# A change to a kernel

A Trainium2 kernel in raw Bass. Each change is traced through the code before it is run; then its result is given, and at the end why.

## The inputs

From the reference program:

~~~python
kernel_name = 'mk_gnn_resnorm_d1_gnn_r32_179265'
_drawn_inputs = setup_inputs
def setup_inputs(seed: int=0):
    np.random.seed(seed)
    _w = jnp.asarray
    def _rec_inputs():
        import jax
        import jax.numpy as jnp
        _gk = jax.random.key(seed)
        x = -0.0003713 + 1 * jax.random.normal(jax.random.fold_in(_gk, 1), (3125, 128), jnp.float32)
        src = jax.random.randint(jax.random.fold_in(_gk, 2), (50000,), 0, 3125, jnp.int32)
        dst = jax.random.randint(jax.random.fold_in(_gk, 3), (50000,), 0, 3125, jnp.int32)
        _o = jnp.argsort(dst, stable=True)
        src = src[_o]
        dst = dst[_o]
        return (x, src, dst)
    x, src, dst = _rec_inputs()
    def _L0_gnn_setup():
        import jax, jax.numpy as jnp
        import numpy as np
        N_NODES = 3125
        N_EDGES = 18750
        H = 128
        NUM_STEPS = 5
        key = jax.random.key(seed)
        ks = jax.random.split(key, 8)
        s = 0.05
        return {'x': jax.random.normal(ks[0], (N_NODES, H), dtype=jnp.float32), 'edge_index': jax.random.randint(ks[1], (2, N_EDGES), 0, N_NODES, dtype=jnp.int64), 'W_msg': jax.random.normal(ks[2], (H, H), dtype=jnp.float32) * s, 'b_msg': jax.random.normal(ks[3], (H,), dtype=jnp.float32) * s, 'W_ih': jax.random.normal(ks[4], (3 * H, H), dtype=jnp.float32) * s, 'W_hh': jax.random.normal(ks[5], (3 * H, H), dtype=jnp.float32) * s, 'b_ih': jax.random.normal(ks[6], (3 * H,), dtype=jnp.float32) * s, 'b_hh': jax.random.normal(ks[7], (3 * H,), dtype=jnp.float32) * s}
    _L0_gnn_all = _L0_gnn_setup()
    _L0_gnn_in = {k: v for k, v in _L0_gnn_all.items() if k in ('W_msg', 'b_msg', 'W_ih', 'W_hh', 'b_ih', 'b_hh')}
    del _L0_gnn_all
    return {'x': x, 'src': src, 'dst': dst, 'L0_gnn_W_msg': _L0_gnn_in['W_msg'], 'L0_gnn_b_msg': _L0_gnn_in['b_msg'], 'L0_gnn_W_ih': _L0_gnn_in['W_ih'], 'L0_gnn_W_hh': _L0_gnn_in['W_hh'], 'L0_gnn_b_ih': _L0_gnn_in['b_ih'], 'L0_gnn_b_hh': _L0_gnn_in['b_hh']}
def setup_inputs(seed=0):
    import zlib
    import numpy as np
    out = dict(_drawn_inputs(seed))
    spreads = {}
    factors = {}
    for name, (base, spread) in spreads.items():
        noise = np.random.default_rng([zlib.crc32(name.encode()), seed]).standard_normal(out[name].shape)
        drawn = base * np.exp(spread * noise) if base else spread * noise
        out[name] = jnp.asarray(drawn.astype(out[name].dtype))
    for name, factor in factors.items():
        out[name] = (out[name] * factor).astype(out[name].dtype)
    return out
~~~

## The kernel

This version passes the check below. Parts that the changes do not touch are left out, as marked.

~~~python
from contextlib import ExitStack
import concourse.bass as bass
from concourse import mybir
ALU = mybir.AluOpType
ACT = mybir.ActivationFunctionType
F32 = mybir.dt.float32
F32R = mybir.dt.float32r
F16 = mybir.dt.float16
BF16 = mybir.dt.bfloat16
I32 = mybir.dt.int32
U16 = mybir.dt.uint16
P = 128
H = 128
STEPS = 5
EPS = 1e-5
ROUND = 1.5 * 2.0 ** 23
GROUP = 16
RANGES = P // GROUP
WIN = 384
CHUNKS = WIN // P
REPEAT = 128
BANKS = 8
BANK = 512
PAIR = 2
LAG = 2
COUNT_BANKS = (6, 7)
RING = 3
SLOTS = 4
MIXED_SLOTS = 5
LINE = 32
R_BANK, Z_BANK, IN_BANK, HN_BANK = 0, 1, 2, 7
AGG_BANKS = (4, 5)
MSG_BANKS = (3, 6)
MIXED_BANK = 6
LEGS = (("upper", 0), ("lower", 0), ("upper", 1), ("mixed", 3), ("upper", 2), ("lower", 1), ("lower", 2))
ORDER = (0, 1, 2, 3, 4, 5, 6, 12, 7, 8, 9, 10, 11)
EARLY = 8
def gnn_kernel(nc, x, src, dst, w_msg, b_msg, w_ih, w_hh, b_ih, b_hh, out):
    N = x.shape[0]
    E = src.shape[0]
    KT = -(-N // P)
    GT = P // GROUP
    TAIL = N - (KT - 1) * P
    GLAST = -(-TAIL // GROUP)
    KLAST = GLAST * GROUP
    NG = (KT - 1) * GT + GLAST
    SETS = 2
    GS = NG // SETS
    RB = NG * GROUP // RANGES
    HB = RB // 2
    NP = RANGES * RB
    WORDS = NP // 2
    DR = 125
    DW = E // DR
    UNITS = -(-KT // 2)
    RW = 2 * WORDS // len(LEGS)
    BLOCKS = WORDS // RW
    REST = WORDS - BLOCKS * RW
    assert GS * SETS == NG and NP == NG * GROUP and NP >= N and DR * DW == E and 2 * REST == RW <= BANK
    assert (KT - 1) % 2 == 0 and 2 * BLOCKS == COUNT_BANKS[0] and 2 * KLAST == P and WIN > 2 * REPEAT
    with ExitStack() as ctx:
        def sb(name, shape, dt):
            return ctx.enter_context(nc.sbuf_tensor(name, shape, dt))
        def sem(name):
            return ctx.enter_context(nc.semaphore(name))
        def lines(size):
            return -(-size // LINE) * LINE
        TILE = WORDS * 4
        AT_PARTS = KT * TILE
        AT_S = AT_PARTS + KT * 2 * H * 4
        STAGE = 2 * GT * HB * 4
        ARENA = lines(nc.sbuf_base)
        def at(name, shape, dt, offset):
            return nc.alloc_sbuf_tensor_at(name, shape, dt, offset=ARENA + offset)
        top = [AT_S]
        def following(name, shape, dt):
            size = 2 if dt in (F16, BF16, U16) else 4
            for n in shape[1:]:
                size *= n
            tensor = at(name, shape, dt, top[0])
            top[0] += lines(size)
            return tensor
        A = at("A", [P, KT, WORDS], F32R, 0)
# ... lines 84 to 88 left out
        parts = at("parts", [P, KT, 2, H], F32R, AT_PARTS)
        parts_f32 = parts[:, :, :, :].rearrange("p k t h -> p (k t h)").bitcast(F32).rearrange(
            "p (k t h) -> p k t h", k=KT, t=2)
# ... lines 92 to 112 left out
        def work(name, n):
            tensor = at(name, [P, n], F32, where[0])
            where[0] += lines(n * 4)
            return tensor[:, :]
# ... lines 117 to 122 left out
        x_nodes = at("x_nodes", [P, KT, H], F32, 0)
        w_raw = at("w_raw", [P, 7, P], F32, KT * H * 4)
        edge_at = [lines(KT * H * 4 + 7 * P * 4)]
        def prep(name, n, dt):
            tensor = at(name, [P, n], dt, edge_at[0])
            edge_at[0] += lines(n * 4)
            return tensor[:, :]
        dst_rows = prep("dst_rows", DW, I32)
        below = prep("below", NG, F32)
        thr_row = prep("thr_row", NG, F32)
        row_of = prep("row_of", SETS * DW, I32).rearrange("p (s w) -> p s w", s=SETS)
        win_dst = prep("win_dst", SETS * WIN, I32).rearrange("p (s w) -> p s w", s=SETS)
        win_src = prep("win_src", SETS * WIN, I32).rearrange("p (s w) -> p s w", s=SETS)
        key = prep("key", SETS * WIN, F32).rearrange("p (s w) -> p s w", s=SETS)
        valid = prep("valid", SETS * WIN, F32).rearrange("p (s w) -> p s w", s=SETS)
        rng = prep("rng", SETS * WIN, F32).rearrange("p (s w) -> p s w", s=SETS)
        rowin = prep("rowin", SETS * WIN, F32).rearrange("p (s w) -> p s w", s=SETS)
        place_c, place_q, word_side = prep("place_c", WIN, I32), prep("place_q", WIN, I32), prep("word_side", WIN, F32)
        def gen(name, n, dt=F32):
            return prep(name, n, dt)
        g_msg = gen("g_msg", KT * H).rearrange("p (k h) -> p k h", k=KT)
        g_agg, g_iota, g_hot = gen("g_agg", NP), gen("g_iota", NP), gen("g_hot", NP)
        g_src, g_c, g_q = gen("g_src", DW, I32), gen("g_c", DW, I32), gen("g_q", DW, I32)
        g_row, g_last, g_edge, g_zero = gen("g_row", DW), gen("g_last", DW), gen("g_edge", H), gen("g_zero", P)
        g_index, g_idle = gen("g_index", 1, I32), gen("g_idle", 2)
        assert edge_at[0] <= (KT - 2) * TILE
        final = at("final", [P, KT, WORDS], F32, 0)
        y = final[:, :, 0:H]
        res = final[:, :, H:2 * H]
        stats = final[:, :, 2 * H:2 * H + 6]
        mv = final[:, :, 2 * H + 8:2 * H + 10]
# ... lines 154 to 156 left out
        arena = sb("arena", [P, (top[0] + ARENA - nc.sbuf_base + LINE) // 4], F32)
        hT = sb("hT", [P, NP], F32)
        ident = sb("ident", [P, P], F32)
        wT = sb("wT", [P, 7, P], F32)
        bmsg = sb("bmsg", [P, H], F32)
        small = sb("small", [P, 32], F32)
        assert arena is not None
        PS = ctx.enter_context(nc.psum_tensor("PS", [P, BANKS, BANK], F32))
# ... lines 165 to 170 left out
        before = small[0:GS, 13:15]
# ... lines 172 to 179 left out
        def span(flat, b):
            kind, i = LEGS[b]
            if kind == "mixed":
                return flat.rearrange("p (s w) -> p s w", s=2)[:, :, BLOCKS * RW:WORDS]
            lo = (WORDS if kind == "lower" else 0) + i * RW
            return flat[:, lo:lo + RW]
        def like(flat, b):
            return flat.rearrange("p (s w) -> p s w", s=2) if LEGS[b][0] == "mixed" else flat
        def leg_of(p):
            side, w = divmod(p, WORDS)
            return LEGS.index(("mixed", BLOCKS) if w >= BLOCKS * RW else (("upper", "lower")[side], w // RW))
        def updates_for(lo, hi):
            return 1 + max(leg_of(p) for p in range(lo, min(hi, NP)))
        dst_in, x_in, w_in, b_in = (sem(n) for n in ("dst_in", "x_in", "w_in", "b_in"))
# ... lines 194 to 205 left out
        h_ready, msg_made, msg32_ready, high_ready, parts_ready = (
            sem(n) for n in ("h_ready", "msg_made", "msg32_ready", "high_ready", "parts_ready"))
# ... lines 208 to 222 left out
        messages = nc.dram_tensor("messages", (N, H), F32, kind="Internal").ap()
        MU = -(-KT // 4)
        def by_place(nodes, tiles):
            whole = nodes[0:(KT - 1) * P, :].rearrange("(k q c) h -> q c k h", q=GT, c=GROUP)
            pairs = [(whole[q], tiles[q:P:GT, 0:KT - 1, :]) for q in range(GT)]
            for q in range(-(-TAIL // GROUP)):
                n = min(GROUP, TAIL - q * GROUP)
                first_node = (KT - 1) * P + q * GROUP
                pairs.append((nodes[first_node:first_node + n, :], tiles[q:q + GLAST * (n - 1) + 1:GLAST, KT - 1, :]))
            return pairs
        dst_2d = dst.rearrange("(a b) -> a b", b=DW)
        src_2d = src.rearrange("(a b) -> a b", b=DW)
        MOVES = GT + -(-TAIL // GROUP)
        def width(u):
            return min(2, KT - 2 * u)
        def groups(k):
            return GT if k < KT - 1 else GLAST
        def stores(k):
            return 16 * RANGES * (k // 2 + 1)
        def unit_needs(i):
            u = ORDER[i]
            return updates_for(2 * P * u, 2 * P * (u + 1))
        IN_FIRST = {2: (0,), 4: (1, 2), 6: (3, 4)}
        AT_PIECE = {6: (8, 9), 7: (10,), 8: (11,), 9: (12,)}
        AT_PIECE_FIRST = {1: (5,), 2: (6,), 3: (7,), 6: (8, 9), 7: (10,), 8: (11,), 9: (12,)}
        def late_units(t):
            return range(5 if t == 1 else EARLY, UNITS)
        PIECES = UNITS
        EXPANDED = tuple(b for b in range(len(LEGS)) if LEGS[b][0] != "upper")
        def piece(t, b, e):
            return ((t - 1) * len(EXPANDED) + EXPANDED.index(b)) * PIECES + e
        def slot_free(t, b, e):
            order, e_before = divmod(piece(t, b, e) - SLOTS, PIECES)
            if e_before == PIECES - 1:
                return agg_made, order // len(EXPANDED) * len(LEGS) + EXPANDED[order % len(EXPANDED)] + 1
            return ring_used, order * (PIECES - 1) + e_before + 1
        def tiles_of(e):
            return slice(2 * ORDER[e], 2 * ORDER[e] + width(ORDER[e]))
        def piece_out(t, b, e, lo=0, hi=RW):
            return ring[:, piece(t, b, e) % SLOTS, 0:width(ORDER[e]), lo:hi]
        QUADS = -(-KT // 4)
        IN_LEG = {4: (0,), 6: (1, 2)}
        AFTER = (3, 6, 4, 5)
        TURNS = (0, 1, 2) + AFTER
        def quad(g):
            return range(4 * g, min(4 * g + 4, KT)), (KLAST if 4 * g == KT - 1 else P)
        RES_ORDER = tuple(k for g in TURNS for k in quad(g)[0])
        LEAVING = tuple(k for k in RES_ORDER[4:] if k < KT - 1)
        def leave(k):
            return out[k * P:(k + 1) * P, :].rearrange("(q c) h -> c q h", q=GT, c=GROUP), res[:, k, :]
        def msg32(t, i):
            buffer = msg32_first[:, :, :, :] if t == 0 else msg32_later
            return buffer[:, (t * UNITS + i) % 2, :, :]
        def msg_bank(t, i):
            return MSG_BANKS[(t * UNITS + i) % 2]
        block = ctx.enter_context(nc.Block())
        @block.sync
        def _(sp):
            sp.dma_start(dst_rows[0:DR, :], dst_2d).then_inc(dst_in, 16)
            sp.wait_ge(tail_zeroed, 1)
            for nodes, places in by_place(x, x_nodes):
                sp.dma_start(places, nodes).then_inc(x_in, 16)
            sp.wait_ge(flag_set, 1)
            fast = sp.value_load(flag, min_val=0, max_val=1)
            with sp.If(fast == 1):
                for k in range(KT - 1):
                    sp.wait_ge(count_kept, GT * (k + 1))
                    for r in range(RANGES):
                        sp.dma_start(A_words[:, k, r * HB:(r + 1) * HB],
                                     stage[r * GROUP:(r + 1) * GROUP, k % 2, :, :]).then_inc(stored[k % 2], 16)
                sp.wait_ge(count_kept, NG)
                sp.wait_ge(spread_used, (KT - LAG) * BLOCKS)
                for r in range(RANGES):
                    sp.dma_start(A_words[0:KLAST, KT - 1, r * HB:(r + 1) * HB],
                                 stage[r * GROUP:(r + 1) * GROUP, 0, 0:GLAST, :]).then_inc(stored[0], 16)
                sp.wait_ge(stored[0], stores(KT - 1))
                sp.dma_start(A_words[KLAST:P, KT - 1, :], A_words[0:KLAST, KT - 1, :]).then_inc(doubled, 16)
                sp.wait_ge(agg_made, (STEPS - 2) * len(LEGS) + 2)
                sp.wait_ge(y_zeroed, 1)
                for nodes, places in by_place(x, y):
                    sp.dma_start(places, nodes).then_inc(x2_in, 16)
            with sp.Else():
                sp.dma_start(g_src[0:DR, :], src_2d).then_inc(gs_src_in, 16)
                with sp.Fori(0, STEPS) as t:
                    sp.wait_ge(gs_msg_kept, t * MU + (MU + 1))
                    for nodes, places in by_place(messages, g_msg):
                        sp.dma_start(nodes, places).then_inc(gs_msg_stored, 16)
                sp.wait_ge(gs_msg_stored, 16 * MOVES * STEPS + 16)
                sp.wait_ge(gs_gates_made, STEPS * RANGES)
                sp.wait_ge(y_zeroed, 1)
                for nodes, places in by_place(x, y):
                    sp.dma_start(places, nodes).then_inc(x2_in, 16)
            tiles, _ = quad(0)
            sp.wait_ge(res_made, len(tiles))
            whole = out[0:len(tiles) * P, :].rearrange("(k q c) h -> q c k h", q=GT, c=GROUP)
            for q in range(GT):
                sp.dma_start(whole[q], res[q:P:GT, 0:len(tiles), :]).then_inc(out_stored, 16)
            for k in LEAVING[0::2]:
                sp.wait_ge(res_made, RES_ORDER.index(k) + 1)
                sp.dma_start(*leave(k)).then_inc(out_stored, 16)
            sp.wait_ge(out_stored, 16 * (GT + len(LEAVING[0::2])))
        @block.gpsimd
        def _(pool):
            nc.gpsimd.memset(x_nodes[:, KT - 1, :], 0.0).then_inc(tail_zeroed, 1)
            nc.gpsimd.iota(thr_row[0:DR, :], pattern=[[GROUP, NG]], base=0, channel_multiplier=0,
                           allow_small_or_imprecise_dtypes=True)
            nc.gpsimd.iota(thr_part, pattern=[[GROUP * GS, SETS]], base=0, channel_multiplier=GROUP,
                           allow_small_or_imprecise_dtypes=True)
            nc.gpsimd.memset(ones, 1.0).then_inc(consts_made, 1)
            nc.gpsimd.memset(ident[:, :], 0.0).then_inc(zeroed, 1)
            pool.wait_ge(zeroed, 1)
            nc.gpsimd.affine_select(out=ident[:, :], in_=ident[:, :], compare_op=ALU.not_equal, fill=1.0,
                                    base=0, pattern=[[-1, P]], channel_multiplier=1).then_inc(consts_made, 1)
            nc.gpsimd.iota(iota_row, pattern=[[1, RB]], base=0, channel_multiplier=0,
                           allow_small_or_imprecise_dtypes=True)
            nc.gpsimd.iota(iota_key.rearrange("p m c -> p (m c)"), pattern=[[1, P], [0, PAIR * CHUNKS]], base=1,
                           channel_multiplier=0, allow_small_or_imprecise_dtypes=True)
            nc.gpsimd.memset(eps, EPS).then_inc(consts_made, 1)
            pool.wait_ge(rows_set, 1)
            for s in range(SETS):
                nc.gpsimd.indirect_dma_start(
                    out=row_of[0:GS, s, :], out_offset=None, in_=dst_2d,
                    in_offset=bass.IndirectOffsetOnAxis(ap=row_i[:, s:s + 1], axis=0)).then_inc(rows_in, 16)
            pool.wait_ge(starts_set, 1)
            for s in range(SETS):
                for data, to in ((dst_2d, win_dst), (src_2d, win_src)):
                    nc.gpsimd.indirect_dma_start(
                        out=to[0:GS, s, :], out_offset=None, in_=data,
                        in_offset=bass.IndirectOffsetOnAxis(ap=start_i[:, s:s + 1], axis=1)).then_inc(windows_in[s], 16)
            pool.wait_ge(flag_set, 1)
            fast = pool.value_load(flag, min_val=0, max_val=1)
            with pool.If(fast == 1):
                pool.wait_ge(counted, NG)
                for k in range(KT - 1):
                    if k == KT - 2:
                        pool.wait_ge(stored[k % 2], stores(k))
                    if k >= MIXED_SLOTS:
                        pool.wait_ge(mixed_used, k - MIXED_SLOTS + 1)
                    nc.gpsimd.tensor_copy(mixed[:, k % MIXED_SLOTS, REST:RW], A_low[:, k, BLOCKS * RW:WORDS]).then_inc(mixed_low, 1)
                k = KT - 1
                pool.wait_ge(stored[0], stores(k))
                pool.wait_ge(mixed_used, k - MIXED_SLOTS + 1)
                nc.gpsimd.tensor_copy(mixed[0:KLAST, k % MIXED_SLOTS, REST:RW],
                                      A_low[0:KLAST, k, BLOCKS * RW:WORDS]).then_inc(mixed_low, 1)
                pool.wait_ge(n_made, len(LEGS))
                pool.wait_ge(doubled, 16)
                for t in range(1, STEPS):
                    for b in EXPANDED:
                        for e in range(PIECES):
                            if t == STEPS - 1 and LEGS[b][0] == "mixed" and e == SLOTS:
                                pool.wait_ge(agg_made, (STEPS - 2) * len(LEGS) + 2)
                                nc.gpsimd.memset(y[:, KT - 1, :], 0.0).then_inc(y_zeroed, 1)
                            if piece(t, b, e) >= SLOTS:
                                pool.wait_ge(*slot_free(t, b, e))
                            lo = LEGS[b][1] * RW
                            if LEGS[b][0] == "mixed":
                                nc.gpsimd.tensor_copy(piece_out(t, b, e, REST, RW), A_low[:, tiles_of(e), lo:WORDS]).then_inc(ring_made, 1)
                            else:
                                nc.gpsimd.tensor_copy(piece_out(t, b, e), A_low[:, tiles_of(e), lo:lo + RW]).then_inc(ring_made, 1)
            with pool.Else():
                nc.gpsimd.iota(g_iota, pattern=[[1, NP]], base=0, channel_multiplier=0,
                               allow_small_or_imprecise_dtypes=True)
                nc.gpsimd.memset(g_zero, 0.0).then_inc(gs_consts, 1)
                def hold_wait(n):
                    pool.wait_ge(gs_idle, n)
                    nc.gpsimd.tensor_tensor(g_idle[:, 1:2], g_idle[:, 0:1], g_idle[:, 0:1], ALU.add).then_inc(gs_idle, 1)
                nc.gpsimd.memset(g_idle[:, 0:1], 0.0).then_inc(gs_idle, 1)
                with pool.Fori(0, STEPS) as t:
                    pool.wait_ge(gs_msg_stored, t * (16 * MOVES) + (16 * MOVES + 16))
                    hold_wait(t * (DW + 1) + 1)
                    with pool.Fori(0, DW) as e:
                        pool.wait_ge(gs_index, t * DW + (e + 1))
                        hold_wait(t * (DW + 1) + (e + 2))
                        nc.gpsimd.indirect_dma_start(
                            out=g_edge[0:DR, :], out_offset=None, in_=messages,
                            in_offset=bass.IndirectOffsetOnAxis(ap=g_index[0:DR, :], axis=0)).then_inc(gs_edges_in, 16)
                pool.wait_ge(gs_edges_in, 16 * DW * STEPS)
                pool.wait_ge(gs_gates_made, STEPS * RANGES)
                nc.gpsimd.memset(y[:, KT - 1, :], 0.0).then_inc(y_zeroed, 1)
            pool.wait_ge(res_made, RES_ORDER.index(KT - 1) + 1)
            for nodes, places in by_place(out, res)[GT:]:
                pool.dma_start(nodes, places).then_inc(tail_stored, 16)
            pool.wait_ge(tail_stored, 16 * (MOVES - GT))
        @block.tensor
        def _(pe):
            def message(t, i):
                u = ORDER[i]
                n_before = t * UNITS + i
                if t > 0:
                    pe.wait_ge(h_ready, (t - 1) * len(LEGS) + unit_needs(i))
                if n_before >= 2:
                    pe.wait_ge(msg32_ready, n_before - 1)
                for k in range(2 * u, 2 * u + width(u)):
                    for side in range(2 if k == KT - 1 else 1):
                        n = KLAST if k == KT - 1 else P
                        mm = pe.matmul(PS[side * n:(side + 1) * n, msg_bank(t, i), k % 2 * H:(k % 2 + 1) * H],
                                       hT[:, k * P:k * P + n], wT[:, 6, :], start=True, stop=True)
                mm.then_inc(msg_made, 1)
            def turn_back(g):
                tiles, n = quad(g)
                place = TURNS.index(g)
                if place >= 2:
                    pe.wait_ge(y_made, place - 1)
                for k in tiles:
                    mm = pe.transpose(PS[0:n, MSG_BANKS[place % 2], (k % 4) * P:(k % 4 + 1) * P],
                                      hT[:, k * P:k * P + n], ident[:, :])
                mm.then_inc(out_turned, 1)
            pe.wait_ge(consts_made, 1)
            pe.wait_ge(below_made, 1)
            for s in range(SETS):
                mm = pe.matmul(PS[0:GS, 0, s:s + 1], below[0:DR, s * GS:(s + 1) * GS], ones[0:DR, :],
                               start=True, stop=True)
            mm.then_inc(rows_counted, 1)
            pe.wait_ge(consts_made, 3)
            pe.wait_ge(w_in, 48)
            for g in range(7):
                mm = pe.transpose(PS[:, 6 + g // 4, (g % 4) * P:(g % 4 + 1) * P], w_raw[:, g, :], ident[:, :])
            mm.then_inc(w_turned, 1)
            pe.wait_ge(x_in, 16 * MOVES)
            for k in range(KT):
                b = k // 4
                if k % 4 == 0 and b >= 2:
                    pe.wait_ge(x_kept, b - 1)
                n = KLAST if k == KT - 1 else P
                mm = pe.transpose(PS[:, 4 + b % 2, (k % 4) * P:(k % 4) * P + n], x_nodes[0:n, k, :], ident[0:n, 0:n])
                if k % 4 == 3 or k == KT - 1:
                    mm.then_inc(x_turned, 1)
            pe.wait_ge(w_kept, 1)
            pe.wait_ge(x_kept, -(-KT // 4))
            for u in range(len(MSG_BANKS)):
                message(0, u)
            for s in range(SETS):
                pe.wait_ge(keys_made, s + 1)
                for a, t in enumerate((key, rowin)):
                    for c in range(CHUNKS):
                        mm = pe.transpose(PS[:, (0, 1, 4, 5)[2 * s + a], c * GS:(c + 1) * GS],
                                          t[0:GS, s, c * P:(c + 1) * P], ident[0:GS, 0:GS])
                mm.then_inc(keys_turned, 1)
            pe.wait_ge(matched_made, 1)
            for s in range(SETS):
                mm = pe.matmul(PS[0:1, 7, 0:1], matched[:, s:s + 1], ones[0:GS, :], start=(s == 0), stop=(s == 1))
            mm.then_inc(matched_summed, 1)
            for u in range(len(MSG_BANKS), UNITS):
                message(0, u)
            pe.wait_ge(flag_set, 1)
            fast = pe.value_load(flag, min_val=0, max_val=1)
            with pe.If(fast == 1):
                def count(g):
                    pe.wait_ge(hots_ready, g + 1)
                    if g >= 2:
                        pe.wait_ge(count_kept, g - 1)
                    for c in range(CHUNKS):
                        mm = pe.matmul(PS[:, COUNT_BANKS[g % 2], 0:RB], hot_key[:, g // PAIR % 2, :, g % PAIR * CHUNKS + c],
                                       hot_row[:, g % RING, c, :], start=(c == 0), stop=(c == CHUNKS - 1))
                    mm.then_inc(counted, 1)
                def both_parts(k, bank, moving, start=False, stop=False):
                    n = KLAST if k == KT - 1 else P
                    for part in range(2):
                        mm = pe.matmul(PS[:, bank, 0:RW], parts[0:n, k, part, :], moving[0:n],
                                       start=start and part == 0, stop=stop and part == 1, skip_group_check=True)
                    return mm
                def upper(k, j, stop=False):
                    return both_parts(k, j, A[:, k, j * RW:(j + 1) * RW], start=k == 0, stop=stop)
                def lower(k, j, buffer, stop=False):
                    return both_parts(k, BLOCKS + j, buffer[:, j, :], start=k == 0, stop=stop)
                def lower_now(k, j):
                    pe.wait_ge(spread_made, k * BLOCKS + j + 1)
                    lower(k, j, spread).then_inc(spread_used, 1)
                def mixed_now(k):
                    pe.wait_ge(mixed_low, k + 1)
                    pe.wait_ge(mixed_high, k + 1)
                    return both_parts(k, MIXED_BANK, mixed[:, k % MIXED_SLOTS, :], start=k == 0, stop=k == KT - 1)
                pe.wait_ge(parts_ready, UNITS)
                for k in range(KT):
                    for q in range(groups(k)):
# ... lines 498 to 523 left out
                for j in range(BLOCKS):
                    upper(KT - 1, j, stop=True).then_inc(first_made, 1)
                for j in range(BLOCKS):
                    pe.wait_ge(last_made, j + 1)
                    lower(KT - 1, j, spread_last, stop=True).then_inc(first_made, 1)
                mixed_now(KT - 1).then_inc(first_made, 1)
                def gates(t, b, units=()):
# ... lines 531 to 545 left out
                    for g, bank in enumerate((R_BANK, Z_BANK)):
                        pe.matmul(like(PS[:, bank, 0:RW], b), wT[:, 3 + g, :], hb, start=True, stop=False)
                        mm = pe.matmul(like(PS[:, bank, 0:RW], b), wT[:, g, :], gb, start=False, stop=True)
                    mm.then_inc(rz_made, 1)
                    for i in units:
                        message(t + 1, i)
                    if done:
                        pe.wait_ge(pre_ready, done)
                    pe.matmul(like(PS[:, HN_BANK, 0:RW], b), wT[:, 5, :], hb, start=True, stop=True)
                    pe.matmul(like(PS[:, IN_BANK, 0:RW], b), wT[:, 2, :], gb, start=True, stop=True).then_inc(n_made, 1)
                for b in range(len(LEGS)):
                    gates(0, b, IN_FIRST.get(b, ()))
                def product(t, b, e):
# ... lines 559 to 571 left out
                    if e == PIECES - 1:
                        mm.then_inc(agg_made, 1)
                    elif kind != "upper":
                        mm.then_inc(ring_used, 1)
                def step(t):
                    last = t == STEPS - 1
                    for b in range(len(LEGS)):
# ... lines 579 to 581 left out
                        for e in range(PIECES):
                            if b == 0:
                                for i in (AT_PIECE_FIRST if t == 1 else AT_PIECE).get(e, ()):
                                    message(t, i)
                                pe.wait_ge(parts_ready, t * UNITS + e + 1)
                            if b > 0 and e == PIECES // 2:
                                gates(t, b - 1)
# ... lines 589 to 602 left out
            with pe.Else():
                pe.wait_ge(gs_consts, 1)
                pe.wait_ge(h_ready, RANGES)
                with pe.Fori(0, STEPS) as t:
                    pe.wait_ge(h_ready, t * RANGES + RANGES)
                    for u in range(MU):
                        pe.wait_ge(gs_msg_kept, t * MU + (u + 1))
                        for k in range(4 * u, min(4 * u + 4, KT)):
                            n = KLAST if k == KT - 1 else P
                            mm = pe.matmul(PS[0:n, 0, (k % 4) * H:(k % 4 + 1) * H], hT[:, k * P:k * P + n], wT[:, 6, :],
                                           start=True, stop=True)
                        mm.then_inc(gs_msg_made, 1)
                    pe.wait_ge(gs_msg_kept, t * MU + (MU + 1))
                    for r in range(RANGES):
                        pe.matmul(PS[:, r, 0:RB], g_zero, g_iota[:, 0:RB], start=True, stop=False, skip_group_check=True)
                    with pe.Fori(0, DW) as e:
                        pe.wait_ge(gs_edges_in, t * (16 * DW) + e * 16 + 16)
                        pe.wait_ge(gs_hot, t * DW + (e + 1))
                        for r in range(RANGES):
                            mm = pe.matmul(PS[:, r, 0:RB], g_edge[0:DR, :], g_hot[0:DR, r * RB:(r + 1) * RB],
                                           start=False, stop=False, skip_group_check=True)
                        mm.then_inc(gs_used, 1)
                    for r in range(RANGES):
                        mm = pe.matmul(PS[:, r, 0:RB], g_zero, g_iota[:, 0:RB], start=False, stop=True,
                                       skip_group_check=True)
                    mm.then_inc(gs_summed, 1)
                    pe.wait_ge(gs_agg_kept, t + 1)
                    for b in range(RANGES):
# ... lines 631 to 635 left out
                        pe.matmul(PS[:, 4, 0:RB], wT[:, 5, :], hb, start=True, stop=True)
                        pe.matmul(PS[:, 5, 0:RB], wT[:, 2, :], gb, start=True, stop=True).then_inc(gs_gates_made, 1)
                pe.wait_ge(h_ready, STEPS * RANGES + RANGES)
                for g in TURNS:
                    turn_back(g)
        @block.scalar
        def _(act):
# ... lines 643 to 645 left out
            act.dma_start(bmsg[:, :], bass.AP(tensor=b_msg.tensor, offset=b_msg.offset,
                                              ap=[[0, P], [1, H]])).then_inc(b_in, 16)
            with nc.allow_non_contiguous_dma(reason="biases to partitions, 384 numbers each"):
                act.dma_start(bih, b_ih.rearrange("(g p) -> p g", p=P)).then_inc(b_in, 16)
                act.dma_start(bhh, b_hh.rearrange("(g p) -> p g", p=P)).then_inc(b_in, 16)
            act.wait_ge(w_turned, 1)
            nc.scalar.activation(wT[:, 0:4, :], PS[:, 6, :].rearrange("p (g h) -> p g h", g=4), ACT.Copy)
            nc.scalar.activation(wT[:, 4:7, :], PS[:, 7, 0:3 * P].rearrange("p (g h) -> p g h", g=3),
                                 ACT.Copy).then_inc(w_kept, 1)
            for b in range(-(-KT // 4)):
                n = min(4 * P, NP - 4 * b * P)
                act.wait_ge(x_turned, b + 1)
                nc.scalar.activation(hT[:, 4 * b * P:4 * b * P + n], PS[:, 4 + b % 2, 0:n],
                                     ACT.Copy).then_inc(x_kept, 1)
            def high_part(t, i):
                u = ORDER[i]
                act.wait_ge(msg32_ready, t * UNITS + i + 1)
                if width(u) == 2:
                    nc.scalar.activation(parts[:, 2 * u:2 * u + 2, 0, :], msg32(t, i), ACT.Copy).then_inc(high_ready, 1)
                else:
                    nc.scalar.activation(parts[0:KLAST, KT - 1, 0, :], msg32(t, i)[0:KLAST, 0, :], ACT.Copy)
                    nc.scalar.activation(parts[KLAST:P, KT - 1, 1, :], msg32(t, i)[KLAST:P, 0, :],
                                         ACT.Copy).then_inc(high_ready, 1)
            def deviation(quads):
                for g in quads:
                    tiles, n = quad(g)
                    a, z = tiles[0], tiles[-1] + 1
                    act.wait_ge(quad_made, TURNS.index(g) + 1)
                    last = nc.scalar.activation(std[0:n, a:z, 0], mv[0:n, a:z, 1], ACT.Sqrt, bias=eps[0:n, :])
                    last.then_inc(std_made, 1)
            def keep_slots(s):
                act.wait_ge(keys_turned, s + 1)
                nc.scalar.activation(
                    keyT[:, s * GS * CHUNKS:(s + 1) * GS * CHUNKS].rearrange("p (g c) -> p c g", c=CHUNKS),
                    PS[:, (0, 4)[s], 0:CHUNKS * GS].rearrange("p (c g) -> p c g", c=CHUNKS),
                    ACT.Copy).then_inc(slots_kept, 1)
                nc.scalar.activation(
                    rowT[s][:, :].rearrange("p (g c) -> p c g", c=CHUNKS),
                    PS[:, (1, 5)[s], 0:CHUNKS * GS].rearrange("p (c g) -> p c g", c=CHUNKS),
                    ACT.Copy).then_inc(slots_kept, 1)
            keep_slots(0)
            keep_slots(1)
            for i in range(UNITS):
                high_part(0, i)
            act.wait_ge(consts_made, 3)
            act.wait_ge(flag_set, 1)
            fast = act.value_load(flag, min_val=0, max_val=1)
            with act.If(fast == 1):
                def keep_count(k, q):
                    g = k * GT + q
                    act.wait_ge(counted, g + 1)
                    nc.scalar.activation(stage_high[:, k % 2, q, :], PS[:, COUNT_BANKS[g % 2], 0:HB], ACT.Copy)
                    nc.scalar.activation(stage_low[:, k % 2, q, :], PS[:, COUNT_BANKS[g % 2], HB:RB],
                                         ACT.Copy).then_inc(count_kept, 1)
                def spread_block(k, j):
                    if k:
                        act.wait_ge(spread_used, (k - 1) * BLOCKS + j + 1)
                    nc.scalar.activation(spread[:, j, :], A_low[:, k, j * RW:(j + 1) * RW],
                                         ACT.Copy).then_inc(spread_made, 1)
                for k in range(KT):
                    if k >= LAG:
# ... lines 707 to 713 left out
                for j in range(BLOCKS):
                    nc.scalar.activation(spread_last[0:KLAST, j, :], A_low[0:KLAST, KT - 1, j * RW:(j + 1) * RW],
                                         ACT.Copy).then_inc(last_made, 1)
                for bank in (0, 2, 3, 5):
                    act.wait_ge(first_made, bank + 1)
                    lo = bank * RW if bank < BLOCKS else WORDS + (bank - BLOCKS) * RW
                    nc.scalar.activation(first[:, lo:lo + RW], PS[:, bank, 0:RW], ACT.Copy).then_inc(kept_by_act, 1)
                def keep_agg(t, b):
                    done = (t - 1) * len(LEGS) + b
                    act.wait_ge(agg_made, done + 1)
                    act.wait_ge(n_made, done + len(LEGS))
                    nc.scalar.activation(agg, PS[:, AGG_BANKS[(t * len(LEGS) + b) % 2], 0:RW], ACT.Copy).then_inc(agg_kept, 1)
                def sigmoids(t, b):
                    done = t * len(LEGS) + b
                    act.wait_ge(rz_made, done + 1)
                    if done:
                        act.wait_ge(n_half, done)
                    nc.scalar.activation(gate_r, PS[:, R_BANK, 0:RW], ACT.Sigmoid, bias=brz[:, 0:1])
                    if done >= 2:
                        act.wait_ge(zd_made, done - 1)
                    nc.scalar.activation(gate_z[done % 2], PS[:, Z_BANK, 0:RW], ACT.Sigmoid, bias=brz[:, 1:2]).then_inc(rz_ready, 1)
                def candidate(t, b):
                    done = t * len(LEGS) + b
                    act.wait_ge(pre_ready, done + 1)
                    if done:
                        act.wait_ge(h_ready, done)
                    nc.scalar.activation(cand, pre_n, ACT.Tanh, bias=bih[:, 2:3]).then_inc(cand_ready, 1)
# ... lines 741 to 782 left out
        def _(dve):
            order = [0]
            def link(ins):
                order[0] += 1
                ins.then_inc(prep_chain, 1)
                dve.wait_ge(prep_chain, order[0])
            dve.wait_ge(dst_in, 16)
            link(nc.vector.tensor_copy(first_dst, dst_rows[0:DR, 0:1]))
            def message(t, i):
                w = width(ORDER[i])
                n_before = t * UNITS + i
                dve.wait_ge(msg_made, n_before + 1)
                if n_before >= 2:
                    dve.wait_ge(parts_ready, n_before - 1)
                nc.vector.tensor_tensor(msg32(t, i)[:, 0:w, :],
                                        PS[:, msg_bank(t, i), 0:w * H].rearrange("p (k h) -> p k h", k=w),
                                        bmsg[:, :].unsqueeze(1).to_broadcast([P, w, H]),
                                        ALU.add).then_inc(msg32_ready, 1)
            def low_part(t, i):
                u = ORDER[i]
                dve.wait_ge(high_ready, t * UNITS + i + 1)
                if width(u) == 2:
                    nc.vector.tensor_tensor(parts[:, 2 * u:2 * u + 2, 1, :], msg32(t, i),
                                            parts_f32[:, 2 * u:2 * u + 2, 0, :], ALU.subtract).then_inc(parts_ready, 1)
                    return
                if t == 0:
                    nc.vector.tensor_tensor(parts[0:KLAST, KT - 1, 1, :], msg32(t, i)[0:KLAST, 0, :],
                                            parts_f32[0:KLAST, KT - 1, 0, :], ALU.subtract)
                nc.vector.tensor_tensor(parts[KLAST:P, KT - 1, 0, :], msg32(t, i)[KLAST:P, 0, :],
                                        parts_f32[KLAST:P, KT - 1, 1, :], ALU.subtract).then_inc(parts_ready, 1)
            def both(t, units):
                for i in units:
                    if i == units[0]:
                        message(t, i)
                    if i < units[-1]:
                        message(t, i + 1)
                    low_part(t, i)
            def statistics(g):
                tiles, n = quad(g)
                a, z = tiles[0], tiles[-1] + 1
# ... lines 823 to 836 left out
            def norm(quads):
                for g in quads:
                    tiles, n = quad(g)
                    a, z = tiles[0], tiles[-1] + 1
                    dve.wait_ge(std_made, TURNS.index(g) + 1)
                    nc.vector.reciprocal(rstd[0:n, a:z, 0], std[0:n, a:z, 0]).then_inc(rstd_made, 1)
                for g in quads:
                    tiles, n = quad(g)
                    dve.wait_ge(rstd_made, TURNS.index(g) + 1)
                    for k in tiles:
                        nc.vector.tensor_scalar(res[0:n, k, :], y[0:n, k, :], mv[0:n, k, 0:1], rstd[0:n, k, 0:1],
                                                ALU.subtract, ALU.mult).then_inc(res_made, 1)
            dve.wait_ge(consts_made, 1)
            nc.vector.tensor_scalar(below[0:DR, :], thr_row[0:DR, :], first_dst, None, ALU.is_gt).then_inc(below_made, 1)
            dve.wait_ge(rows_counted, 1)
            link(nc.vector.tensor_scalar(row_f, PS[0:GS, 0, 0:SETS], -1.0, 0.0, ALU.add, ALU.max))
            nc.vector.tensor_copy(row_i, row_f).then_inc(rows_set, 1)
            dve.wait_ge(b_in, 48)
            nc.vector.tensor_tensor(brz, bih[:, 0:2], bhh[:, 0:2], ALU.add)
            dve.wait_ge(rows_in, 32)
# ... lines 857 to 864 left out
            for s in range(SETS):
# ... lines 866 to 880 left out
                link(nc.vector.scalar_tensor_tensor(out=w, in0=v2, scalar=-float(GT - GLAST), in1=w, op0=ALU.mult,
                                                    op1=ALU.add))
                link(nc.vector.tensor_scalar(side, w, float(WORDS), None, ALU.is_ge))
                link(nc.vector.scalar_tensor_tensor(out=w, in0=side, scalar=-float(WORDS), in1=w, op0=ALU.mult, op1=ALU.add))
                link(nc.vector.tensor_scalar(a, w, -(HB - 1) / 2, 1.0 / HB, ALU.add, ALU.mult))
                link(nc.vector.tensor_scalar(a, a, ROUND, None, ALU.add))
                link(nc.vector.tensor_scalar(a, a, ROUND, None, ALU.subtract))
                link(nc.vector.scalar_tensor_tensor(out=w, in0=a, scalar=-float(HB), in1=w, op0=ALU.mult, op1=ALU.add))
                link(nc.vector.scalar_tensor_tensor(out=w, in0=side, scalar=float(HB), in1=w, op0=ALU.mult, op1=ALU.add))
                link(nc.vector.scalar_tensor_tensor(out=k, in0=a, scalar=float(GROUP), in1=k, op0=ALU.mult, op1=ALU.add))
                last = nc.vector.scalar_tensor_tensor(out=k, in0=k, scalar=1.0, in1=v, op0=ALU.add, op1=ALU.mult)
                last.then_inc(keys_made, 1)
                dve.wait_ge(keys_made, s + 1)
            for s in range(SETS):
                link(nc.vector.scalar_tensor_tensor(out=rng[0:GS, s, 0:WIN - REPEAT], in0=win_dst[0:GS, s, REPEAT:WIN],
                                                    scalar=0.0, in1=win_dst[0:GS, s, 0:WIN - REPEAT], op0=ALU.add,
                                                    op1=ALU.is_equal, accum_out=repeats[:, s:s + 1]))
            nc.vector.tensor_tensor(matched, matched, repeats, ALU.subtract).then_inc(matched_made, 1)
            both(0, range(UNITS // 2))
            dve.wait_ge(matched_summed, 1)
            nc.vector.tensor_scalar(flag, PS[0:1, 7, 0:1], float(E), None, ALU.is_equal).then_inc(flag_set, 1)
            both(0, range(UNITS // 2, UNITS))
            dve.wait_ge(slots_kept, 2 * SETS)
            dve.wait_ge(x_kept, -(-KT // 4))
            dve.wait_ge(consts_made, 3)
            dve.wait_ge(flag_set, 1)
            fast = dve.value_load(flag, min_val=0, max_val=1)
            with dve.If(fast == 1):
                def one_hots(g):
                    if g >= RING:
                        dve.wait_ge(counted, g - RING + 1)
                    if g % PAIR == 0:
                        nc.vector.tensor_tensor(
                            hot_key[:, g // PAIR % 2, :, :], iota_key,
# ... lines 915 to 943 left out
                def before_tanh(t, b):
                    done = t * len(LEGS) + b
                    dve.wait_ge(n_made, done + 1)
                    dve.wait_ge(rz_ready, done + 1)
                    if done:
                        dve.wait_ge(h_ready, done)
                    nc.vector.scalar_tensor_tensor(out=pre_n, in0=PS[:, HN_BANK, 0:RW], scalar=bhh[:, 2:3], in1=gate_r,
                                                   op0=ALU.add, op1=ALU.mult).then_inc(n_half, 1)
                    dve.wait_ge(n_half, done + 1)
                    nc.vector.tensor_tensor(pre_n, PS[:, IN_BANK, 0:RW], pre_n, ALU.add).then_inc(pre_ready, 1)
                def less_cand(t, b):
                    dve.wait_ge(cand_ready, t * len(LEGS) + b + 1)
                    nc.vector.tensor_tensor(like(diff, b), span(hT[:, :], b), like(cand, b), ALU.subtract).then_inc(d_made, 1)
                def times_z(t, b):
                    done = t * len(LEGS) + b
                    dve.wait_ge(d_made, done + 1)
                    nc.vector.tensor_tensor(diff, gate_z[done % 2], diff, ALU.mult).then_inc(zd_made, 1)
                def new_h(t, b):
                    dve.wait_ge(zd_made, t * len(LEGS) + b + 1)
                    nc.vector.tensor_tensor(span(hT[:, :], b), like(cand, b), like(diff, b), ALU.add).then_inc(h_ready, 1)
                def after_tanh(t, b):
                    less_cand(t, b)
                    times_z(t, b)
                    new_h(t, b)
                def expand_high(t, b, pieces):
                    for e in pieces:
                        dve.wait_ge(*slot_free(t, b, e))
                        nc.vector.tensor_copy(piece_out(t, b, e, 0, REST),
                                              A_high[:, tiles_of(e), BLOCKS * RW:WORDS]).then_inc(ring_high, 1)
# ... lines 973 to 1020 left out
            with dve.Else():
# ... lines 1022 to 1041 left out
                with dve.Fori(0, STEPS) as t:
# ... lines 1043 to 1057 left out
                    for b in range(RANGES):
# ... lines 1059 to 1065 left out
                        dve.wait_ge(gs_cand_ready, c + (b + 1))
                        nc.vector.tensor_tensor(diff[:, 0:RB], hb, cand[:, 0:RB], ALU.subtract).then_inc(gs_d_made, 1)
                        dve.wait_ge(gs_d_made, c + (b + 1))
                        nc.vector.tensor_tensor(diff[:, 0:RB], gate_z[0][:, 0:RB], diff[:, 0:RB], ALU.mult).then_inc(gs_zd_made, 1)
# ... lines 1070 to 1074 left out
_INS = ['x', 'src', 'dst', 'L0_gnn_W_msg', 'L0_gnn_b_msg', 'L0_gnn_W_ih', 'L0_gnn_W_hh', 'L0_gnn_b_ih', 'L0_gnn_b_hh']
def kernel(**inputs):
# ... lines 1077 to 1082 left out
    for name in _INS:
        a = _np.ascontiguousarray(inputs[name])
        arrays[f"in_{name}"] = a
        args.append(nc.dram_tensor(f"in_{name}", a.shape, _mybir.dt.from_np(a.dtype), kind="ExternalInput").ap())
    args.append(nc.dram_tensor("out", inputs['x'].shape, _mybir.dt.float32, kind="ExternalOutput").ap())
# ... lines 1088 to 1091 left out
~~~

## The check

Each version is built for the chip and then run in the instruction-level simulator with its race detector on. The run must end, and the outputs must be finite and agree with the reference within bounds. A version can fail by a data race, a semaphore race, a deadlock, NaN or inf, wrong values, a read of memory that it has not written, or a refusal by the build. The simulator fills memory that was never written with NaN and refuses most reads of bytes that still belong to an earlier tile.

## Change 1, to the kernel above

~~~diff
--- before.py
+++ after.py
@@ -138,6 +138,8 @@
         rng = prep("rng", SETS * WIN, F32).rearrange("p (s w) -> p s w", s=SETS)
         rowin = prep("rowin", SETS * WIN, F32).rearrange("p (s w) -> p s w", s=SETS)
         place_c, place_q, word_side = prep("place_c", WIN, I32), prep("place_q", WIN, I32), prep("word_side", WIN, F32)
+        ones_row = at("ones_row", [1, P], F32, edge_at[0])
+        edge_at[0] += lines(P * 4)
         def gen(name, n, dt=F32):
             return prep(name, n, dt)
         g_msg = gen("g_msg", KT * H).rearrange("p (k h) -> p k h", k=KT)
@@ -329,6 +331,7 @@
             nc.gpsimd.iota(thr_part, pattern=[[GROUP * GS, SETS]], base=0, channel_multiplier=GROUP,
                            allow_small_or_imprecise_dtypes=True)
             nc.gpsimd.memset(ones, 1.0).then_inc(consts_made, 1)
+            nc.gpsimd.memset(ones_row[:, :], 1.0)
             nc.gpsimd.memset(ident[:, :], 0.0).then_inc(zeroed, 1)
             pool.wait_ge(zeroed, 1)
             nc.gpsimd.affine_select(out=ident[:, :], in_=ident[:, :], compare_op=ALU.not_equal, fill=1.0,
@@ -349,6 +352,18 @@
                     nc.gpsimd.indirect_dma_start(
                         out=to[0:GS, s, :], out_offset=None, in_=data,
                         in_offset=bass.IndirectOffsetOnAxis(ap=start_i[:, s:s + 1], axis=1)).then_inc(windows_in[s], 16)
+            for i in range(UNITS):
+                u = ORDER[i]
+                pool.wait_ge(msg32_ready, i + 1)
+                if width(u) == 2:
+                    nc.gpsimd.tensor_tensor(parts[:, 2 * u:2 * u + 2, 1, :], msg32(0, i),
+                                            parts_f32[:, 2 * u:2 * u + 2, 0, :], ALU.subtract).then_inc(parts_ready, 1)
+                    continue
+                pool.wait_ge(parts_ready, i)
+                nc.gpsimd.tensor_tensor(parts[0:KLAST, KT - 1, 1, :], msg32(0, i)[0:KLAST, 0, :],
+                                        parts_f32[0:KLAST, KT - 1, 0, :], ALU.subtract)
+                nc.gpsimd.tensor_tensor(parts[KLAST:P, KT - 1, 0, :], msg32(0, i)[KLAST:P, 0, :],
+                                        parts_f32[KLAST:P, KT - 1, 1, :], ALU.subtract).then_inc(parts_ready, 1)
             pool.wait_ge(flag_set, 1)
             fast = pool.value_load(flag, min_val=0, max_val=1)
             with pool.If(fast == 1):
@@ -415,8 +430,10 @@
                 for k in range(2 * u, 2 * u + width(u)):
                     for side in range(2 if k == KT - 1 else 1):
                         n = KLAST if k == KT - 1 else P
-                        mm = pe.matmul(PS[side * n:(side + 1) * n, msg_bank(t, i), k % 2 * H:(k % 2 + 1) * H],
-                                       hT[:, k * P:k * P + n], wT[:, 6, :], start=True, stop=True)
+                        to = PS[side * n:(side + 1) * n, msg_bank(t, i), k % 2 * H:(k % 2 + 1) * H]
+                        mm = pe.matmul(to, hT[:, k * P:k * P + n], wT[:, 6, :], start=True, stop=t > 0)
+                        if t == 0:
+                            mm = pe.matmul(to, ones_row[:, 0:n], bmsg[0:1, :], start=False, stop=True)
                 mm.then_inc(msg_made, 1)
             def turn_back(g):
                 tiles, n = quad(g)
@@ -449,8 +466,9 @@
                     mm.then_inc(x_turned, 1)
             pe.wait_ge(w_kept, 1)
             pe.wait_ge(x_kept, -(-KT // 4))
-            for u in range(len(MSG_BANKS)):
-                message(0, u)
+            pe.wait_ge(b_in, 48)
+            for i in range(UNITS):
+                message(0, i)
             for s in range(SETS):
                 pe.wait_ge(keys_made, s + 1)
                 for a, t in enumerate((key, rowin)):
@@ -462,8 +480,6 @@
             for s in range(SETS):
                 mm = pe.matmul(PS[0:1, 7, 0:1], matched[:, s:s + 1], ones[0:GS, :], start=(s == 0), stop=(s == 1))
             mm.then_inc(matched_summed, 1)
-            for u in range(len(MSG_BANKS), UNITS):
-                message(0, u)
             pe.wait_ge(flag_set, 1)
             fast = pe.value_load(flag, min_val=0, max_val=1)
             with pe.If(fast == 1):
@@ -683,10 +699,21 @@
                     rowT[s][:, :].rearrange("p (g c) -> p c g", c=CHUNKS),
                     PS[:, (1, 5)[s], 0:CHUNKS * GS].rearrange("p (c g) -> p c g", c=CHUNKS),
                     ACT.Copy).then_inc(slots_kept, 1)
+            def first_message(i):
+                u = ORDER[i]
+                n, w = (P, 2) if width(u) == 2 else (KLAST, 1)
+                act.wait_ge(msg_made, i + 1)
+                made = PS[:, msg_bank(0, i), 0:w * H].rearrange("p (k h) -> p k h", k=w)
+                nc.scalar.activation(parts[0:n, 2 * u:2 * u + w, 0, :], made[0:n], ACT.Copy)
+                if n < P:
+                    nc.scalar.activation(parts[n:P, 2 * u:2 * u + w, 1, :], made[n:P], ACT.Copy)
+                if i >= 2:
+                    act.wait_ge(parts_ready, i - 1)
+                nc.scalar.activation(msg32(0, i)[:, 0:w, :], made, ACT.Copy).then_inc(msg32_ready, 1)
+            for i in range(UNITS):
+                first_message(i)
             keep_slots(0)
             keep_slots(1)
-            for i in range(UNITS):
-                high_part(0, i)
             act.wait_ge(consts_made, 3)
             act.wait_ge(flag_set, 1)
             fast = act.value_load(flag, min_val=0, max_val=1)
@@ -800,14 +827,11 @@
                                         ALU.add).then_inc(msg32_ready, 1)
             def low_part(t, i):
                 u = ORDER[i]
-                dve.wait_ge(high_ready, t * UNITS + i + 1)
+                dve.wait_ge(high_ready, (t - 1) * UNITS + i + 1)
                 if width(u) == 2:
                     nc.vector.tensor_tensor(parts[:, 2 * u:2 * u + 2, 1, :], msg32(t, i),
                                             parts_f32[:, 2 * u:2 * u + 2, 0, :], ALU.subtract).then_inc(parts_ready, 1)
                     return
-                if t == 0:
-                    nc.vector.tensor_tensor(parts[0:KLAST, KT - 1, 1, :], msg32(t, i)[0:KLAST, 0, :],
-                                            parts_f32[0:KLAST, KT - 1, 0, :], ALU.subtract)
                 nc.vector.tensor_tensor(parts[KLAST:P, KT - 1, 0, :], msg32(t, i)[KLAST:P, 0, :],
                                         parts_f32[KLAST:P, KT - 1, 1, :], ALU.subtract).then_inc(parts_ready, 1)
             def both(t, units):
@@ -896,10 +920,8 @@
                                                     scalar=0.0, in1=win_dst[0:GS, s, 0:WIN - REPEAT], op0=ALU.add,
                                                     op1=ALU.is_equal, accum_out=repeats[:, s:s + 1]))
             nc.vector.tensor_tensor(matched, matched, repeats, ALU.subtract).then_inc(matched_made, 1)
-            both(0, range(UNITS // 2))
             dve.wait_ge(matched_summed, 1)
             nc.vector.tensor_scalar(flag, PS[0:1, 7, 0:1], float(E), None, ALU.is_equal).then_inc(flag_set, 1)
-            both(0, range(UNITS // 2, UNITS))
             dve.wait_ge(slots_kept, 2 * SETS)
             dve.wait_ge(x_kept, -(-KT // 4))
             dve.wait_ge(consts_made, 3)
~~~

### Trace

1. The diff, in order:
 - `ones_row`, a [1, 128] F32 tensor, is placed in the arena at `edge_at[0]`; the g_* buffers move up by 512 bytes.
 - Pool memsets `ones_row` between the `ones` memset and the `ident` memset.
 - Pool gains the thirteen step-0 low parts after the window DMAs: it waits on `msg32_ready`, writes `parts`, and increments `parts_ready`.
 - PE `message` at t == 0 adds a K=1 bias matmul into banks 3 and 6.
 - PE waits `b_in` 48 and runs all 13 messages before the key transposes; the later loop goes.
 - ACT `first_message` copies PSUM to the high parts and to msg32, before `keep_slots`; `high_part(0, i)` goes.
 - DVE `low_part` waits `(t - 1) * UNITS + i + 1`; its t == 0 branch goes.
 - DVE loses both `both(0, ...)` calls.

2. Sizes: KT = 25, TAIL = 53, GLAST = 4, KLAST = 64, NG = 196, NP = 3136, WORDS = 1568, TILE = 6272, UNITS = 13, DW = 400. The prep buffers before the new one add up to 16384 + 1600 + 800 + 800 + 3200 + 6144 + 12288 + 4608 = 45824 bytes, so `ones_row` covers 45824 to 46336, inside tile 7 of A. The g_* buffers add about 62 KB, and the asserted limit `(KT - 2) * TILE` is 144256. The assertion holds.

3. Could A overwrite `ones_row` too soon? Sync stores tile 7 after `count_kept`, which needs `counted`, incremented by PE after its thirteen messages. The queue-order fact for matmuls is that they complete in program order (the Trainium skill, TensorE page), so the reads are over.

4. Is `ones_row` written before PE reads it? Its memset carries no increment. It touches partition 0 only, which belongs to core 0. The following `ident` memset increments `zeroed`, Pool waits for it, and the affine_select and eps memset then bring `consts_made` to 3. The Trainium skill's GPSIMD page says that completion needs all eight cores, and each core takes its next instruction after its own share. Core 0 has therefore finished `ones_row`. PE waits `consts_made` 3 before the messages.

5. `bmsg[0:1, :]` comes by DMA. `pe.wait_ge(b_in, 48)` is the full count of three DMAs on that semaphore, so the row has landed. Both operands of the bias matmul start at partition 0 with K = 1, and the product is bmsg repeated over n rows, the value that DVE used to add.

6. Accumulation flags, unit 0 in bank 3: k = 0 has start=True into columns 0:128, then the bias matmul with start=False finds the bits set and adds. k = 1 starts and clears the whole bank's bits, but columns 0:128 are already complete and their data remains. Its own bias then adds in 128:256. Unit 12, at i = 7, uses partitions 0:64 and then 64:128, which are different quadrants. For t > 0, `stop=t > 0` is True and no bias is added, so DVE's addition there counts it once.

7. The message ring, with real counts. PE i = 0 writes bank 3, i = 1 bank 6. ACT waits `msg_made` 1, copies to the high part, copies to msg32 and increments `msg32_ready` to 1. PE i = 2 waits `msg32_ready` 1: both ACT reads of bank 3 came before that increment on a strict FIFO engine. Middle, i = 7: PE waits 6, covering i = 5 in the same bank. Last, i = 12: it waits 11, covering i = 10. No bank is rewritten while ACT reads it.

8. The msg32 slots: ACT at i = 2 waits `parts_ready` 1 before it rewrites slot 0, and Pool increments that after reading unit 0. At i = 12 it waits 11, which covers i = 10. Pool at i reads msg32 and the high part after `msg32_ready` i + 1; both high-part copies precede that increment on ACT.

9. The narrow unit: ACT writes `parts[0:64, 24:25, 0, :]` and `parts[64:128, 24:25, 1, :]`; Pool fills the opposite halves after `parts_ready` 7, which earlier units have supplied. The shapes [64, 1, 128] agree. All Pool operands are in SBUF, so its lack of a PSUM route is respected. The subtraction's output keeps the F32R dtype it had on DVE.

10. Is there a deadlock? Pool reaches its loop after `starts_set`. DVE reaches that through `rows_counted`, which PE supplies first, then `b_in` and `rows_in`; lines 857 to 864 are left out, so their exact body is not seen. PE's messages need ACT, ACT needs Pool, and Pool needs no key work. Key transposes then wait `keys_made` from DVE, whose windows Pool has already issued. ACT runs its messages before `keep_slots`, the same order as PE. DVE's flag waits `matched_summed`, after all of these. No cycle appears.

11. Mixed incrementers: ACT gives `msg32_ready` 1 to 13 and DVE gives 14 onward; Pool gives `parts_ready` 1 to 13 and DVE gives 14 onward. Can a DVE increment meet an earlier wait? PE waits `parts_ready` 13 before counting, and the first messages at t = 1 come in `gates(0, ...)`, long after. So `msg_made` 14, and hence DVE's first increment, follows Pool's last wait. DVE `message(1, 0)` needs `parts_ready` 12, already met.

12. `high_ready` now starts with ACT's t = 1 calls, and DVE at t = 1, i = 0 waits 1; the counts agree. Any other wait on it in left-out lines is not seen.

13. What did the removed DVE block protect? `one_hots` now may begin while Pool still handles units 10 and 11 (i = 11 and 12). DVE has `slots_kept` 4, so ACT's msg32 writes are finished, but Pool's last reads are not ordered with DVE. This would matter only if the hot buffers shared bytes with msg32_first or parts; their placement is left out. The count matmuls themselves wait `parts_ready` 13, which orders banks 6 and 3 and the stage writes that follow `counted`. Bank 7 is read by DVE before `flag_set`, which PE waits for.

14. Moving msg32 and parts writes earlier, before key work finishes: parts starts at 156800, beyond the prep limit of 144256, so no prep buffer is hit. msg32_first's address is left out and remains a small doubt.

15. Forecast: nothing printed yields a fault. The riskiest new access is Pool's read of msg32 and the high part, closed by `pool.wait_ge(msg32_ready, i + 1)`, with slot reuse closed by `act.wait_ge(parts_ready, i - 1)`. The main remaining risk is an unseen alias between msg32_first and the one-hot buffers, which would be a data race. A pass is expected.

Verdict before the run: it passes the check (chance of passing: 76 in 100).

### Result

The version failed with a data race.

~~~text
RaceCondition: Serialization hazard (Pool instruction with Q7 core 4 reading SBUF partitions 64-79 then Pool instruction with Q7 core 0 reading SBUF partitions 64-79): the earlier instruction completes at semaphore $113 >= 32 and engine Pool has only waited for $113 >= 0 when the current instruction issues; two Q7 cores both reading, or both writing, the same 16 SBUF partitions at the same time can corrupt data and hang the Pool engine (seen on trn2 hardware). Make the Pool engine wait for the earlier instruction's completion before it issues the current one.
Earlier instruction:
I-474 :  PL DMACopy out=[dt.int32@win_src_80_set:[[768, 98], [1, 384]]] in=[dt.int32@in_src_set:[[400, 125], [1, 400]], dt.int32@small_set+25:[[32, 98], [1, 1]], R[Pool_last_index_472]] queue=qPoolDynamic mode=Copy oob_is_err=True cce_op=AluOpType.bypass single_packet=False ant_dge_precooked=False  update:S[windows_in0]+=16
Current instruction:
I-498 :  PL TensorTensor out=[dt.float32r@parts_50_set+415744:[[6400, 64], [1, 128]]] in=[dt.float32@msg32_first_64_set+33024:[[512, 64], [1, 128]], dt.float32@parts_50_set+415872:[[6400, 64], [1, 128]]] op=AluOpType.subtract  update:S[parts_ready]++1
~~~

## Trying a fix

I-474 is the `win_src` gather for s = 0; its indices in `small` cover 98 partitions, so core 4 reads 64-79. It is the second DMA on `windows_in[0]`, complete at 32. I-498 is unit 12's second subtraction, added at i = 7. Its operands start at `KLAST` = 64, so core 0 reads 64-79. Pool waits only for `msg32_ready` and `parts_ready`, neither ordered after the gathers. The s = 1 gathers, on `windows_in[1]`, have the same gap. The slip recurs behind I-498: unit 7's full-width subtraction puts core 4 on 64-79 with no wait for I-498's `parts_ready` 8. The repair here supplies 32 on both window semaphores before the narrow pair, and 8 after it. Full-width units keep each core on its own partitions, so they need no gather wait.

~~~diff
--- before.py
+++ after.py
@@ -361,8 +361,11 @@
                     continue
                 pool.wait_ge(parts_ready, i)
+                for s in range(SETS):
+                    pool.wait_ge(windows_in[s], 32)
                 nc.gpsimd.tensor_tensor(parts[0:KLAST, KT - 1, 1, :], msg32(0, i)[0:KLAST, 0, :],
                                         parts_f32[0:KLAST, KT - 1, 0, :], ALU.subtract)
                 nc.gpsimd.tensor_tensor(parts[KLAST:P, KT - 1, 0, :], msg32(0, i)[KLAST:P, 0, :],
                                         parts_f32[KLAST:P, KT - 1, 1, :], ALU.subtract).then_inc(parts_ready, 1)
+                pool.wait_ge(parts_ready, i + 1)
             pool.wait_ge(flag_set, 1)
             fast = pool.value_load(flag, min_val=0, max_val=1)
~~~

Each window semaphore gets two increments of 16 from gathers already issued, so 32 is reached without new compute. `parts_ready` reaches 7 before the narrow pair and 8 at its end, so both waits can be met and no cycle arises. The earlier row gathers are likely ordered through DVE's `rows_in` wait and `starts_set`. What remains is a fault that this one hid, above all shared bytes between `msg32_first` and buffers whose placement is left out. Chance of passing: 77 in 100.

The patched version passed the check.

The run confirms that the two additions together suffice; neither was tested alone, and the patched version was not run on a chip. The patch cures the fault: Pool waits for the gathers' completion before the narrow pair, and for that pair before unit 7. It gives up the overlap of the narrow pair with unfinished gathers and with unit 7. The window waits could also stand before the loop, where more subtractions would wait.

## Why change 1 failed

The message gives the rule: two Q7 cores must not both read, or both write, the same 16 partitions unless Pool has waited for the earlier instruction's completion. It reports corruption and a Pool hang on trn2 hardware, so a chip is exposed too. Before the change DVE ran the low parts, and the Pool compute on that path whose start partition is printed started at partition 0, so no core left its own partitions there.

The trace in hindsight. Step 9 missed the fault. It took `pool.wait_ge(parts_ready, i)` as a count "which earlier units have supplied" and then checked shapes, PSUM access and dtype, without asking which Pool instructions that wait leaves uncovered. It asked neither about the gathers before the narrow pair nor about the full-width subtraction after it.

Step 10's "whose windows Pool has already issued" is enough for its deadlock question, but issue is not completion, and no step asked whether the gathers were complete. Step 4 had even used per-core ordering, but only for `ones_row`.

In step 2 the g_* buffers total 59520 bytes, not about 62 KB; its conclusion stands.

Step 15's "nothing printed yields a fault" was false: both instructions of the pair and Pool's waits between them are printed. Its riskiest access, the read of msg32 and the high part, is the one that I-498 makes, but `pool.wait_ge(msg32_ready, i + 1)` closes it only against ACT's writes, not against the gathers' reads of the same partitions. The alias doubt in steps 13 to 15 was not the reported fault. In the patched version Pool's last subtractions still have no printed wait from DVE before `one_hots`, and that version passed the check.

To carry over. When a Pool compute instruction with a nonzero start partition is added, map its cores from that start and check that Pool has waited for the completion of every earlier Pool instruction in which another core reads partitions that the new one reads, or writes partitions that it writes, including the offset reads of indirect DMAs; then check the Pool instructions that follow it in the same way.
